# Attention stage: turning the four-group output tile with PE transposes and summing the groups on the Vector engine

A Trainium2 kernel in raw Bass, reviewed for correctness before it was run.

## The reference

~~~python
import numpy as np
import jax
import jax.numpy as jnp
def _softmax(x, axis=-1):
    return jax.nn.softmax(x, axis=axis)
def _gelu(x):
    return jax.nn.gelu(x, approximate=True)
def _silu(x):
    return jax.nn.silu(x)
def _sigmoid(x):
    return jax.nn.sigmoid(x)
def _layernorm(x, axis=-1, eps=1e-05):
    m = jnp.mean(x, axis=axis, keepdims=True)
    v = jnp.var(x, axis=axis, keepdims=True)
    return (x - m) / jnp.sqrt(v + eps)
def _scatter_add(tgt, idx, src, axis=0):
    return tgt.at[idx].add(src)
def _segment_sum(src, seg, n):
    return jax.ops.segment_sum(src, seg, n)
kernel_name = 'mk_prb_d1_jaxref_r4_cf31a5'
def setup_inputs(seed: int=0):
    np.random.seed(seed)
    _w = jnp.asarray
    def _L0_attn_setup():
        import jax, jax.numpy as jnp
        import numpy as np
        NUM_HEADS = 16
        FOCUS_FACTOR = 1.6
        HEAD_REGION = {0: 0, 1: 1, 2: 2}
        def _region_multipliers(seq_len: int, num_heads: int, factor: float) -> jnp.ndarray:
            first_end = max(1, seq_len // 3)
            second_end = max(first_end + 1, 2 * seq_len // 3)
            pos = jnp.arange(seq_len)
            regions = [pos < first_end, (pos >= first_end) & (pos < second_end), pos >= second_end]
            mult = np.ones((num_heads, seq_len), dtype=np.float32)
            mult = jnp.asarray(mult)
            for h, r in HEAD_REGION.items():
                if h < num_heads:
                    mult = mult.at[h].set(1.0 + (factor - 1.0) * regions[r].astype(jnp.float32))
            return mult
        key = jax.random.key(seed)
        k1, k2, k3, k4, k5 = jax.random.split(key, 5)
        B, S, D = (2, 512, 256)
        return {'hidden_states': jax.random.normal(k1, (B, S, D), dtype=jnp.float32), 'c_attn_w': jax.random.normal(k2, (D, 3 * D), dtype=jnp.float32) * 0.02, 'c_attn_b': jax.random.normal(k3, (3 * D,), dtype=jnp.float32) * 0.02, 'c_proj_w': jax.random.normal(k4, (D, D), dtype=jnp.float32) * 0.02, 'c_proj_b': jax.random.normal(k5, (D,), dtype=jnp.float32) * 0.02}
    _L0_attn_in = _L0_attn_setup()
    def _L0_ffn_setup():
        import jax, jax.numpy as jnp
        import numpy as np
        HID, FFN, E, K = (256, 1024, 8, 2)
        CAP_FACTOR = 1.25
        key = jax.random.key(seed)
        k1, k2, k3, k4 = jax.random.split(key, 4)
        B, T = (4, 512)
        x = jax.random.normal(k1, (B, T, HID), dtype=jnp.float32)
        router_w = jax.random.normal(k2, (E, HID), dtype=jnp.float32) * 0.02
        w1 = jax.random.normal(k3, (E, HID, FFN), dtype=jnp.float32) * 0.02
        w2 = jax.random.normal(k4, (E, FFN, HID), dtype=jnp.float32) * 0.02
        return {'x': x, 'router_w': router_w, 'w1': w1, 'w2': w2}
    _L0_ffn_in = _L0_ffn_setup()
    _d = {'L0_attn_hidden_states': _L0_attn_in['hidden_states'], 'L0_attn_c_attn_w': _L0_attn_in['c_attn_w'], 'L0_attn_c_attn_b': _L0_attn_in['c_attn_b'], 'L0_attn_c_proj_w': _L0_attn_in['c_proj_w'], 'L0_attn_c_proj_b': _L0_attn_in['c_proj_b'], 'L0_ffn_router_w': _L0_ffn_in['router_w'], 'L0_ffn_w1': _L0_ffn_in['w1'], 'L0_ffn_w2': _L0_ffn_in['w2']}
    _x0 = _d['L0_attn_hidden_states']
    _d['L0_attn_hidden_states'] = jax.random.normal(jax.random.fold_in(jax.random.key(seed), 1), (1, 4096, 256), dtype=_x0.dtype)
    del _x0
    return _d
def reference(L0_attn_hidden_states, L0_attn_c_attn_w, L0_attn_c_attn_b, L0_attn_c_proj_w, L0_attn_c_proj_b, L0_ffn_router_w, L0_ffn_w1, L0_ffn_w2):
    def _L0_attn_ref(hidden_states, c_attn_w, c_attn_b, c_proj_w, c_proj_b):
        import jax, jax.numpy as jnp
        import numpy as np
        NUM_HEADS = 16
        FOCUS_FACTOR = 1.6
        HEAD_REGION = {0: 0, 1: 1, 2: 2}
        def _region_multipliers(seq_len: int, num_heads: int, factor: float) -> jnp.ndarray:
            first_end = max(1, seq_len // 3)
            second_end = max(first_end + 1, 2 * seq_len // 3)
            pos = jnp.arange(seq_len)
            regions = [pos < first_end, (pos >= first_end) & (pos < second_end), pos >= second_end]
            mult = np.ones((num_heads, seq_len), dtype=np.float32)
            mult = jnp.asarray(mult)
            for h, r in HEAD_REGION.items():
                if h < num_heads:
                    mult = mult.at[h].set(1.0 + (factor - 1.0) * regions[r].astype(jnp.float32))
            return mult
        B, S, D = hidden_states.shape
        H = NUM_HEADS
        hd = D // H
        qkv = hidden_states @ c_attn_w + c_attn_b
        q, k, v = jnp.split(qkv, 3, axis=-1)
        def _reshape(x):
            return x.reshape(B, S, H, hd).transpose(0, 2, 1, 3)
        q, k, v = (_reshape(q), _reshape(k), _reshape(v))
        scores = jnp.einsum('bhqd,bhkd->bhqk', q, k) / jnp.sqrt(jnp.float32(hd))
        causal = jnp.tril(jnp.ones((S, S), dtype=bool))
        mask_value = jnp.finfo(scores.dtype).min
        scores = jnp.where(causal[None, None], scores, mask_value)
        attn = jax.nn.softmax(scores, axis=-1)
        mult = _region_multipliers(S, H, FOCUS_FACTOR)
        scaled = attn * mult[None, :, None, :]
        scaled = scaled / jnp.sum(scaled, axis=-1, keepdims=True)
        div_heads = jnp.zeros((H,), dtype=bool)
        for h in HEAD_REGION:
            if h < H:
                div_heads = div_heads.at[h].set(True)
        attn = jnp.where(div_heads[None, :, None, None], scaled, attn)
        out = jnp.einsum('bhqk,bhkd->bhqd', attn, v)
        out = out.transpose(0, 2, 1, 3).reshape(B, S, D)
        out = out @ c_proj_w + c_proj_b
        return out
    def _L0_ffn_ref(x, router_w, w1, w2):
        import jax, jax.numpy as jnp
        import numpy as np
        HID, FFN, E, K = (256, 1024, 8, 2)
        CAP_FACTOR = 1.25
        B, T, H = x.shape
        N = B * T
        x_flat = x.reshape(N, H)
        C = max(1, int(CAP_FACTOR * N / E * K))
        logits = x_flat @ router_w.T
        probs = jax.nn.softmax(logits, axis=-1)
        top_v, top_i = jax.lax.top_k(probs, K)
        top_v = top_v / jnp.sum(top_v, axis=-1, keepdims=True)
        out = jnp.zeros_like(x_flat)
        for k in range(K):
            eid = top_i[:, k]
            gate = top_v[:, k]
            onehot = jax.nn.one_hot(eid, E, dtype=jnp.int32)
            pos = jnp.take_along_axis(jnp.cumsum(onehot, axis=0), eid[:, None], axis=1)[:, 0] - 1
            keep = pos < C
            slot = jnp.where(keep, eid * C + pos, E * C)
            buf = jnp.zeros((E * C + 1, H), dtype=x.dtype).at[slot].add(x_flat * keep[:, None].astype(x.dtype))
            expert_in = buf[:E * C].reshape(E, C, H)
            h = jax.nn.gelu(jnp.einsum('ech,ehf->ecf', expert_in, w1), approximate=False)
            y = jnp.einsum('ecf,efh->ech', h, w2)
            tok = y.reshape(E * C, H)[jnp.minimum(slot, E * C - 1)]
            out = out + tok * (gate * keep.astype(x.dtype))[:, None]
        return out.reshape(B, T, H)
    x = L0_attn_hidden_states
    xn = _layernorm(x, axis=-1)
    x = x + _L0_attn_ref(xn, L0_attn_c_attn_w, L0_attn_c_attn_b, L0_attn_c_proj_w, L0_attn_c_proj_b) + _L0_ffn_ref(xn, L0_ffn_router_w, L0_ffn_w1, L0_ffn_w2)
    return x
_drawn_inputs = setup_inputs
def setup_inputs(seed=0):
    import zlib
    import numpy as np
    out = dict(_drawn_inputs(seed))
    spreads = {}
    factors = {'L0_attn_c_attn_w': 8.0,
     'L0_attn_c_attn_b': 7.628,
     'L0_attn_c_proj_w': 6.965,
     'L0_attn_c_proj_b': 12.15,
     'L0_ffn_router_w': 3.443,
     'L0_ffn_w1': 3.074,
     'L0_ffn_w2': 2.993}
    for name, (base, spread) in spreads.items():
        noise = np.random.default_rng([zlib.crc32(name.encode()), seed]).standard_normal(out[name].shape)
        drawn = base * np.exp(spread * noise) if base else spread * noise
        out[name] = jnp.asarray(drawn.astype(out[name].dtype))
    for name, factor in factors.items():
        out[name] = (out[name] * factor).astype(out[name].dtype)
    return out
~~~

## The kernel before

This version passed the check below.

Parts that the change does not touch are left out, as marked.

~~~python
import numpy as np
import concourse.bass as bass
from concourse import mybir
P = 128
F32 = mybir.dt.float32
BF16 = mybir.dt.bfloat16
I32 = mybir.dt.int32
ALU = mybir.AluOpType
ACT = mybir.ActivationFunctionType
AX = mybir.AxisListType.X
S, D, H, HD = 4096, 256, 16, 16
E, F, CAP = 8, 1024, 1280
TOPK = 2
NT = S // P
CH = 512
NCH = S // CH
KD = D // P
KF = F // P
VW = HD + 1
NB = 72
JG = 20
NEG = -1.0e37
FAR = float(1 << 20)
EPS = 1e-5
SPLIT = 3
PAIRS = 6
AUG = PAIRS * HD + SPLIT
QUADS = [(qt, b) for qt in range(NCH - 1, -1, -1) for b in range(qt + 1)]
NQ = len(QUADS)
TILES = [(i, c) for c in range(NCH - 1, -1, -1) for i in range(4 * c, NT)]
NTL = len(TILES)
FIRST_EARLY = min(t for t, (i, c) in enumerate(TILES) if c < 2)
START = 1
CREDIT = 2
RING = 3
def const_layout():
    at, cols = {}, 0
    for name, width in (("ident", P), ("tri", P), ("sel", VW), ("mult", 3 * NT), ("eid", E), ("grid", JG),
                        ("block", NB), ("tok", NT), ("scan", TOPK * E * NT), ("maskT", 4 * P), ("maskS", P)):
        at[name] = (cols, width)
        cols += width
    return at, cols
def const_array():
    at, cols = const_layout()
    c = np.zeros((P, cols), np.float32)
    def put(name, value):
        a, w = at[name]
        c[:, a:a + w] = np.broadcast_to(value, (P, w))
    r = np.arange(P)
    put("ident", np.eye(P))
    put("tri", r[:, None] < r[None, :])
    sel = np.zeros((P, VW))
    for g in range(4):
        sel[32 * g + np.arange(VW), np.arange(VW)] = 1.0
    put("sel", sel)
    first, second = S // 3, 2 * S // 3
    pos = r[:, None] + P * np.arange(NT)[None, :]
    regions = [pos < first, (pos >= first) & (pos < second), pos >= second]
    put("mult", np.concatenate([np.float32(1.0) + np.float32(0.6) * g.astype(np.float32) for g in regions], 1))
    put("eid", np.arange(E) - E)
    put("grid", P * np.arange(JG))
    put("block", np.arange(NB))
    put("tok", pos)
    put("scan", (np.arange(TOPK * E * NT) % NT != 0))
    put("maskT", np.where(r[:, None] > np.arange(-3 * P, P)[None, :], NEG, 0.0))
    put("maskS", np.where(r[None, :] > r[:, None], NEG, 0.0))
    return c
def build(nc, x, w_attn, b_attn, b_qk, w_proj, b_proj, w_router, w1, w2, consts, out):
    at, CW = const_layout()
    from contextlib import ExitStack
    ctx = ExitStack()
    with ctx:
        def sb(name, shape, dt=F32, scope=ctx):
            return scope.enter_context(nc.sbuf_tensor(name, shape, dt))
        fresh = []
        def sem(name):
            fresh.append(ctx.enter_context(nc.semaphore(name)))
            return fresh[-1]
        def start_counts(pool):
            for s in fresh:
                pool.sem_inc(s, START)
            fresh.clear()
        def pool_dma_sems(name, n=2):
            return [ctx.enter_context(nc.semaphore(f"{name}{j}")) for j in range(n)]
        def sems(name, n=2):
            return [sem(f"{name}{j}") for j in range(n)]
        x_rows = x.rearrange("a s d -> (a s) d")
        out_rows = out.rearrange("a s d -> (a s) d")
        xn_dram = nc.dram_tensor("xn_scratch", [S, D], F32, kind="Internal").ap()
        qk_dram = nc.dram_tensor("qk_scratch", [2, SPLIT, D, S], BF16, kind="Internal").ap()
        list_dram = nc.dram_tensor("list_scratch", [NB * P, 1], F32, kind="Internal").ap()
        y_dram = nc.dram_tensor("y_scratch", [NB * P, D], F32, kind="Internal").ap()
        cst = sb("cst", [P, CW])
        def con(name):
            a, w = at[name]
            return cst[:, a:a + w]
        ident = con("ident")
        identb = sb("identb", [P, P], BF16)
        maskT = sb("maskT", [P, 4 * P], BF16)
# ... lines 100 to 135 left out
        def stage_tokens():
            scope = ExitStack()
            with scope:
# ... lines 139 to 142 left out
                psT = [scope.enter_context(nc.psum_tensor(f"psT{j}", [P, KD, CH], F32)) for j in range(2)]
                psV = scope.enter_context(nc.psum_tensor("psV", [P, 4, CH], F32))
# ... lines 145 to 154 left out
                def _(sp):
                    sp.dma_start(cst[:], consts).then_inc(s_const, 16)
                    sp.dma_start(wv[:, :, 0:D], w_attn[:, 2 * D:3 * D].rearrange("(k p) n -> p k n", p=P)).then_inc(s_const, 16)
                    sp.dma_start(wv[:, :, D:D + E], w_router.rearrange("(k p) e -> p k e", p=P)).then_inc(s_const, 16)
                    sp.dma_start(bv[:], b_attn[:, 2 * D:3 * D].to_broadcast([P, D])).then_inc(s_const, 16)
                    with sp.Fori(0, NCH // 2) as i:
                        for j in (0, 1):
                            sp.wait_ge(xn_ready[j], START + 4 * i)
                            sp.dma_start(x_st[j], x_blocks[bass.ds(2 * i + j, 1)].rearrange("c p b d -> (c p) b d")).then_inc(x_loaded[j], 16)
                            sp.dma_start(w1_sb[:, :, bass.ds(2 * i + j, 1), :].rearrange("p k e f -> p (k e) f"),
                                         w1_dram[bass.ds(2 * i + j, 1)].rearrange("e p k f -> (e p) k f")).then_inc(w1_loaded, 16)
                    sp.dma_start(wqk[:], w_attn[:, 0:2 * D].rearrange("(k p) n -> p k n", p=P)).then_inc(s_const, 16)
                    sp.dma_start(bqk[:], b_qk).then_inc(s_const, 16)
                    sp.dma_start(wp[:], w_proj.rearrange("(k p) n -> p k n", p=P)).then_inc(s_const, 16)
                    sp.dma_start(bp[:], b_proj.to_broadcast([P, D])).then_inc(s_const, 16)
                @block.gpsimd
                def _(pool):
                    start_counts(pool)
                    pool.memset(ones[:], 1.0).then_inc(s_pool0, 1)
                    pool.memset(eps[:], EPS).then_inc(s_pool0, 1)
                    pool.memset(v_all[:, :, :, HD:VW], 1.0).then_inc(s_pool0, 1)
                    with pool.Fori(0, NCH // 2) as i:
                        for j in (0, 1):
# ... lines 178 to 188 left out
                def _(dve):
                    dve.wait_ge(s_const, START + 64)
                    dve.tensor_copy(identb[:], ident).then_inc(s_vec0, 1)
                    dve.tensor_copy(maskT[:], con("maskT")).then_inc(s_vec0, 1)
                    dve.tensor_copy(maskS[:], con("maskS")).then_inc(s_vec0, 1)
                    def normalize(n, i, j):
                        dve.wait_ge(x_loaded[j], START + 16 * i + 16)
# ... lines 196 to 200 left out
                        dve.wait_ge(std_ready[j], START + i + 1)
                        dve.reciprocal(rstd[j][:], std[j][:]).then_inc(rstd_ready, 1)
                        dve.wait_ge(rstd_ready, START + n + 1)
                        dve.wait_ge(xT_in_psum[j], START + i)
                        dve.wait_ge(xn_stored[j], START + 16 * i)
                        for b in range(4):
                            dve.tensor_scalar(xn_st[j][:, b, :], x_st[j][:, b, :], mv[j][:, b, 0:1],
                                              rstd[j][:, b:b + 1], ALU.subtract, ALU.mult).then_inc(xn_ready[j], 1)
                    def keep_turned(n, i, j):
                        dve.wait_ge(xT_in_psum[j], START + i + 1)
# ... lines 211 to 213 left out
                    def keep_values(n, i, j):
                        dve.wait_ge(v_in_psum, START + n + 1)
                        for b in range(4):
                            dve.tensor_tensor(v_all[:, :, bass.ds(4 * n + b, 1), 0:HD].rearrange("p h b d -> p h (b d)"),
                                              psV[:, b, 0:D].rearrange("p (h d) -> p h d", h=H),
                                              bv[:].rearrange("p (h d) -> p h d", h=H), ALU.add)
                        dve.tensor_copy(logits[:, bass.ds(4 * n, 4), :], psV[:, :, D:D + E]).then_inc(v_out, 1)
                    def both(n, i, j):
                        keep_turned(n, i, j)
# ... lines 223 to 229 left out
                def _(act):
                    act.wait_ge(s_pool0, START + 3)
                    def normalize(n, i, j):
# ... lines 233 to 235 left out
                        act.wait_ge(xn_ready[j], START + 4 * i + 4)
                        act.dma_start(xn_blocks[bass.ds(n, 1)].rearrange("c p b d -> (c p) b d"), xn_st[j]).then_inc(xn_stored[j], 16)
                    def keep_turned(n, i, j):
                        act.wait_ge(xT_in_psum[j], START + i + 1)
# ... lines 240 to 246 left out
                    for j in (0, 1):
                        act.wait_ge(xn_stored[j], START + 16 * (NCH // 2))
                @block.tensor
                def _(pe):
# ... lines 251 to 270 left out
        def stage_queries():
            scope = ExitStack()
            with scope:
# ... lines 274 to 298 left out
                psQ = [scope.enter_context(nc.psum_tensor(f"psQ{q}", [P, CH], F32)) for q in range(2)]
                psR = [scope.enter_context(nc.psum_tensor(f"psR{q}", [P, TOPK, NT, E], F32)) for q in range(2)]
# ... lines 301 to 303 left out
                ONEHOT_LINKS = 11
# ... lines 305 to 310 left out
                def _(sp):
# ... lines 312 to 315 left out
                    with sp.Fori(0, NCH // 2) as m:
# ... lines 317 to 321 left out
                        sp.dma_start(w2_sb[:, bass.ds(E // 2 + m, 1)].rearrange("p e k d -> p (e k) d"),
                                     w2_dram[bass.ds(E // 2 + m, 1)].rearrange("e p k d -> (e p) k d")).then_inc(w2_loaded, 16)
                    for q in range(2):
                        sp.wait_ge(q_stored[q], START + 16 * 2 * NCH)
                @block.gpsimd
                def _(pool):
# ... lines 328 to 331 left out
                    def scatter(i, first=False):
                        for k in range(TOPK):
                            if not first:
                                pool.wait_ge(listed[k], 16 * i)
                            pool.tensor_copy(sidx[k][:], slot_out[:, k, bass.ds(i, 1)]).then_inc(idx_ready, 1)
                            pool.tensor_copy(stok[k][:], con("tok")[:, bass.ds(i, 1)]).then_inc(idx_ready, 1)
                            wait_apart(pool, "pool", idx_ready, START + 4 * i + 2 * k + 2)
                            pool.indirect_dma_start(out=list_dram, out_offset=bass.IndirectOffsetOnAxis(ap=sidx[k][:, 0:1], axis=0),
# ... lines 340 to 364 left out
                def _(dve):
# ... lines 366 to 373 left out
                    SH = [P, NT, E]
# ... lines 375 to 438 left out
                def _(pe):
                    pe.wait_ge(s_const, START + 128)
                    def count():
                        pe.wait_ge(route, START + ONEHOT_LINKS)
                        rows = onehot[:].rearrange("p k b e -> p (k b e)")
                        pe.matmul(psR[0][:].rearrange("p k b e -> p (k b e)"), con("tri"), rows, start=True, stop=True).then_inc(counted, 1)
                        pe.matmul(psR[1][:].rearrange("p k b e -> p (k b e)"), ones[:], rows, start=True, stop=True).then_inc(counted, 1)
                    count()
                    with pe.Fori(0, NCH) as i:
# ... lines 448 to 453 left out
        def stage_experts():
            scope = ExitStack()
            with scope:
# ... lines 457 to 464 left out
                psX = scope.enter_context(nc.psum_tensor("psX", [P, CH], F32))
                psH = scope.enter_context(nc.psum_tensor("psH", [P, F], F32))
                psHT = scope.enter_context(nc.psum_tensor("psHT", [P, KF, P], F32))
                psY = [scope.enter_context(nc.psum_tensor(f"psY{j}", [P, CH], F32)) for j in range(2)]
# ... lines 469 to 474 left out
                NI = NB // 2
                @block.sync
                def _(sp):
                    sp.dma_start(listed_rows[:], list_dram.rearrange("(b p) o -> b (p o)", p=P)).then_inc(list_loaded, 16)
                    with sp.Fori(0, NI) as i:
                        for j in (0, 1):
                            sp.wait_ge(y_ready, START + 2 * i + j + 1)
                            sp.dma_start(y_dram[bass.ds((2 * i + j) * P, P), :], y_sb[j][:]).then_inc(y_stored[j], 16)
                    for j in (0, 1):
                        sp.wait_ge(y_stored[j], START + 16 * NI)
                @block.gpsimd
                def _(pool):
                    start_counts(pool)
                    pool.wait_ge(tokens_ready, START + 1)
                    def gather(i, first=False):
                        for j in (0, 1):
                            if not first:
                                pool.wait_ge(x_turned, START + 2 * i - 1 + j)
                                pool.wait_ge(gathered[j], 16 * i)
                            pool.tensor_copy(gidx[j][:], tokens[:, bass.ds(2 * i + j, 1)]).then_inc(gidx_ready[j], 1)
                            wait_apart(pool, "pool", gidx_ready[j], START + i + 1)
                            pool.indirect_dma_start(out=xg[j][:], out_offset=None, in_=xn_dram,
# ... lines 497 to 538 left out
                def _(pe):
                    pe.wait_ge(list_loaded, START + 16)
                    pe.transpose(psX[:, 0:NB], listed_rows[:], ident[0:NB, 0:NB]).then_inc(list_turned, 1)
                    pe.wait_ge(tokens_ready, START + 1)
                    def turn_x(n, i, j):
# ... lines 544 to 558 left out
                    def turn_h(n):
                        pe.wait_ge(h_ready, START + n + 1)
                        pe.wait_ge(hT_ready, START + n)
                        for k in range(KF):
                            ins = pe.transpose(psHT[:, k, :], h_sb[:, k * P:(k + 1) * P], ident)
                        ins.then_inc(h_turned, 1)
                    def second(n, i, j):
                        expert = pe.value_load(expert_of[0:1, bass.ds(n, 1)], min_val=0, max_val=E - 1)
                        pe.wait_ge(hT_ready, START + n + 1)
                        if j == 0:
# ... lines 569 to 571 left out
                        for k in range(KF):
                            ins = pe.matmul(psY[j][:, 0:D], hT[:, k, :],
                                            w2_sb[:, bass.ds(expert, 1), k, :].rearrange("p e d -> p (e d)"),
                                            start=(k == 0), stop=(k == KF - 1))
                        ins.then_inc(y_in_psum, 1)
                    turn_x(0, 0, 0)
                    pe.wait_ge(w1_loaded, START + 16 * E)
                    first(0, 0)
                    turn_x(1, 0, 1)
                    pe.wait_ge(w2_loaded, START + 16 * E)
                    with pe.Fori(0, NI - 1) as i:
                        for j in (0, 1):
                            turn_h(2 * i + j)
                            first(2 * i + j + 1, 1 - j)
                            second(2 * i + j, i, j)
                            turn_x(2 * i + j + 2, i + 1, j)
                    turn_h(NB - 2)
                    first(NB - 1, 1)
                    second(NB - 2, NI - 1, 0)
                    turn_h(NB - 1)
                    second(NB - 1, NI - 1, 1)
        def stage_attend(attn, side):
            scope = ExitStack()
            with scope:
                qa = [sb(f"qa{j}", [AUG, S], BF16, scope=scope) for j in range(2)]
                ka = [sb(f"ka{j}", [AUG, S], BF16, scope=scope) for j in range(2)]
                vh = [sb(f"vh{j}", [P, NT, 32], scope=scope) for j in range(2)]
                probs = [sb(f"probs{j}", [P, 4, CH], scope=scope) for j in range(2)]
                oT = [sb(f"oT{j}", [P, CH], scope=scope) for j in range(2)]
                rden = sb("rden", [P, 4, 1], scope=scope)
                mxp = sb("mxp", [P, NT, NCH], scope=scope)
                nm = sb("nm", [P, NT], scope=scope)
                nr = sb("nr", [P, NT], scope=scope)
                nm3 = sb("nm3", [P, SPLIT, NT], BF16, scope=scope)
                mT = sb("mT", [SPLIT * NT, P], BF16, scope=scope)
                psS = scope.enter_context(nc.psum_tensor("psS", [P, RING, CH], F32))
                psM = scope.enter_context(nc.psum_tensor("psM", [P, RING, CH], F32))
                psO = scope.enter_context(nc.psum_tensor("psO", [P, CH], F32))
                psN = scope.enter_context(nc.psum_tensor("psN", [P, CH], F32))
                psMT = psN[:].bitcast(BF16)[0:SPLIT * NT, CH:CH + P]
                aug_ones, pads = sem("aug_ones"), sem("pads")
                late_loaded, early_loaded = sems("late_loaded"), sems("early_loaded")
                v_ready = sem("v_ready")
                s_ready, exp_done, pv_done = sem("s_ready"), sem("exp_done"), sem("pv_done")
                o_copied, o_turned, normed, recip = sem("o_copied"), sem("o_turned"), sem("normed"), sem("recip")
                m_ready, m_done, m_chain = sem("m_ready"), sem("m_done"), sem("m_chain")
                negm_ready, negm_turned, negm_copied, negm_loaded = (
                    sem("negm_ready"), sem("negm_turned"), sem("negm_copied"), sem("negm_loaded"))
                yg = [sb(f"yg{k}", [P, D], scope=scope) for k in range(TOPK)]
                xr = sb("xr", [P, D], scope=scope)
                yidx = [sb(f"yidx{k}", [P, 1], I32, scope=scope) for k in range(TOPK)]
                ygate = [sb(f"ygate{k}", [P, 1], scope=scope) for k in range(TOPK)]
                (y_here, xr_here), side_step = pool_dma_sems("side_rows"), sem("side_step")
                SIDE_STEPS = 9
                M_LINKS = 6
                NI = H // 2 - 1
                LATE, EARLY = 3 * 6 * 16, 6 * 16
                block = scope.enter_context(nc.Block())
                def heads(eng, step):
                    with eng.Fori(0, NI) as i:
                        step(2 * i, 0, 2 * i + 1, i)
                        step(2 * i + 1, 1, 2 * i + 2, i)
                    step(H - 2, 0, H - 1, NI)
                    step(H - 1, 1, None, NI)
                def tiles_of(u):
                    n = NQ - 3
                    return range(NTL * min(u, n) // n, NTL * min(u + 1, n) // n)
                def ends_tile(u):
                    return u == NQ - 1 or QUADS[u + 1][0] != QUADS[u][0]
                def places(u):
                    qt, b = QUADS[u]
                    if b < qt or qt == 0:
                        return [(g, 0, CH) for g in range(4)]
                    return [(0, 0, CH), (1, 0, 3 * P), (2, 0, 2 * P), (2, 2 * P, P)]
                widths = [[sum(w for n, _, w in places(u) if n == m) for m in range(places(u)[3][0] + 1)] for u in range(NQ)]
                first_unit = [sum(len(w) for w in widths[:u]) for u in range(NQ + 1)]
                NU = first_unit[NQ]
# ... lines 649 to 651 left out
                def _(sp):
                    def load(g, j, step):
                        cols = slice((3 - step) * 2 * CH, (4 - step) * 2 * CH)
                        f = bass.ds(g * HD, HD)
                        loaded = early_loaded if step == 3 else late_loaded
                        r = 0
                        for which in range(SPLIT):
                            n = SPLIT - which
                            sp.dma_start(qa[j][r:r + n * HD, cols], qk_dram[0, 0:n, f, cols]).then_inc(loaded[j], 16)
                            sp.dma_start(ka[j][r:r + n * HD, cols],
                                         qk_dram[1, which:which + 1, f, cols].to_broadcast([n, HD, 2 * CH])).then_inc(loaded[j], 16)
                            r += n * HD
                    def negm(g, j):
# ... lines 665 to 682 left out
                def _(pool):
                    start_counts(pool)
                    for j in (0, 1):
                        pool.memset(ka[j][PAIRS * HD:AUG, :], 1.0).then_inc(aug_ones, 1)
                    pool.wait_ge(aug_ones, START + 2)
                    for j in (0, 1):
                        pool.memset(vh[j][:, :, VW:32], 0.0).then_inc(pads, 1)
                    pool.wait_ge(pads, START + 2)
                    for g in (0, 1):
                        pool.tensor_copy(vh[g][:, :, 0:VW], v_all[:, g]).then_inc(v_ready, 1)
                    def side_sum(n):
                        at_step = [0]
# ... lines 695 to 698 left out
                        cols = bass.ds(n, 1)
                        pool.dma_start(xr[:], x_rows[bass.ds(n * P, P), :]).then_inc(xr_here, 16)
                        for k in range(TOPK):
                            after(pool.tensor_copy(yidx[k][:], slot_in[:, k, cols]))
# ... lines 703 to 709 left out
                        for k in range(TOPK):
                            after(pool.tensor_scalar(yg[k][:], yg[k][:], ygate[k][:, 0:1], None, ALU.mult))
                        after(pool.tensor_tensor(yg[0][:], yg[0][:], xr[:], ALU.add))
                        after(pool.tensor_tensor(side[:, cols, :].rearrange("p b d -> p (b d)"), yg[0][:], yg[1][:], ALU.add))
                        assert at_step[0] == SIDE_STEPS
                    def step(h, j, g, i):
                        side_sum(2 * h)
                        side_sum(2 * h + 1)
                        if g is not None and not isinstance(g, int):
                            pool.wait_ge(pv_done, START + NQ * h + NQ + CREDIT)
                            pool.tensor_copy(vh[j][:, :, 0:VW], v_all[:, bass.ds(h + 2, 1)].rearrange("p h b d -> p (h b) d")).then_inc(v_ready, 1)
                    heads(pool, step)
                @block.vector
                def _(dve):
                    dve.memset(mxp[:], -3.0e38).then_inc(m_chain, 1)
                    dve.wait_ge(m_chain, START + 1)
                    dve.sem_inc(m_done, RING)
                    def tile(g, t):
                        i, c = TILES[t]
                        w = min(CH, (i + 1) * P - c * CH)
                        dve.wait_ge(m_ready, START + NTL * g + t + 1)
                        dve.tensor_reduce(mxp[:, i, c:c + 1], psM[:, t % RING, 0:w], AX, ALU.max).then_inc(m_done, 1)
                    def finish(g):
                        n = [0]
                        def link(ins):
                            n[0] += 1
                            ins.then_inc(m_chain, 1)
                            dve.wait_ge(m_chain, START + M_LINKS * g + n[0] + 1)
                        dve.wait_ge(m_done, START + NTL * g + NTL + RING)
                        link(dve.tensor_reduce(nm[:], mxp[:], AX, ALU.max))
                        link(dve.tensor_scalar(nm[:], nm[:], -1.0, None, ALU.mult))
                        dve.wait_ge(negm_turned, START + g)
                        link(dve.tensor_copy(nm3[:, 0, :], nm[:]))
                        link(dve.tensor_tensor(nr[:], nm[:], nm3[:, 0, :], ALU.subtract))
                        link(dve.tensor_copy(nm3[:, 1, :], nr[:]))
                        link(dve.tensor_tensor(nm3[:, 2, :], nr[:], nm3[:, 1, :], ALU.subtract))
                        assert n[0] == M_LINKS
                    def keep_negm(g):
                        dve.wait_ge(negm_turned, START + g + 1)
                        dve.wait_ge(negm_loaded, START + 16 * SPLIT * g)
                        dve.tensor_copy(mT[:], psMT).then_inc(negm_copied, 1)
                    def normalize(h, qt, q):
                        dve.wait_ge(o_turned, START + q + 1 + CREDIT)
                        o = psN[:, 0:P].rearrange("p (b d) -> p b d", b=4)
                        dve.reciprocal(rden[:], o[:, :, HD:VW]).then_inc(recip, 1)
                        dve.wait_ge(recip, START + q + 1)
                        dve.tensor_tensor(attn[:, 4 * qt:4 * qt + 4, bass.ds(h * HD, HD)], o[:, :, 0:HD],
                                          rden[:].to_broadcast([P, 4, HD]), ALU.mult).then_inc(normed, 1)
                    for t in range(NTL):
                        tile(0, t)
                    finish(0)
                    keep_negm(0)
                    def step(h, j, g, i):
                        for u in range(NQ + 2):
                            if g is not None and u < NQ:
                                for t in tiles_of(u):
                                    tile(g, t)
                                if u == NQ - 4:
                                    finish(g)
                                if u == NQ - 1:
                                    keep_negm(g)
                            if u >= 2 and ends_tile(u - 2):
                                qt = QUADS[u - 2][0]
                                normalize(h, qt, NCH * h + NCH - 1 - qt)
                    heads(dve, step)
                @block.scalar
                def _(act):
                    act.sem_inc(exp_done, RING)
                    def exps(h, u):
                        for m, w in enumerate(widths[u]):
                            n = first_unit[u] + m
                            act.wait_ge(s_ready, START + NU * h + n + 1)
                            if m == 0:
                                act.wait_ge(pv_done, START + NQ * h + u + 1)
                            act.activation(probs[u % 2][:, m, 0:w], psS[:, n % RING, 0:w], ACT.Exp).then_inc(exp_done, 1)
                    def o_copy(h, u):
                        q = NCH * h + NCH - 1 - QUADS[u][0]
                        act.wait_ge(pv_done, START + NQ * h + u + 1 + CREDIT)
                        act.wait_ge(o_turned, START + q + 1)
                        act.copy(oT[(NCH - 1 - QUADS[u][0]) % 2][:], psO[:]).then_inc(o_copied, 1)
                    def step(h, j, g, i):
                        for u in range(NQ):
# ... lines 792 to 797 left out
                def _(pe):
                    pe.sem_inc(pv_done, CREDIT)
                    pe.sem_inc(o_turned, CREDIT)
                    pe.wait_ge(aug_ones, START + 2)
                    pe.wait_ge(pads, START + 2)
                    def tile(g, jg, t):
# ... lines 804 to 806 left out
                        pe.wait_ge(m_done, START + NTL * g + t + 1)
                        ins = pe.matmul(psM[:, t % RING, 0:w], qa[jg][0:PAIRS * HD, i * P:(i + 1) * P], ka[jg][0:PAIRS * HD, c * CH:c * CH + w],
                                        start=True, stop=not diagonal)
                        if diagonal:
                            ins = pe.matmul(psM[:, t % RING, w - P:w], identb[:], maskS[:], start=False, stop=True)
                        ins.then_inc(m_ready, 1)
                    def scores(h, j, u, g):
                        qt, b = QUADS[u]
                        m, col, w = places(u)[g]
                        n = first_unit[u] + m
                        kb = 4 * b + g
                        if col == 0:
                            pe.wait_ge(exp_done, START + NU * h + before(n) + 1 + RING)
                        out_at = psS[:, n % RING, :]
                        ins = pe.matmul(out_at[:, col:col + w], ka[j][:, kb * P:(kb + 1) * P],
                                        qa[j][:, (qt + 1) * CH - w:(qt + 1) * CH], start=True, stop=b < qt)
                        if b == qt:
                            m = P if w < CH or g == 0 else (g + 1) * P
                            ins = pe.matmul(out_at[:, col:col + m], identb[:], maskT[:, 4 * P - m:4 * P], start=False, stop=True)
                        if col + w == widths[u][places(u)[g][0]]:
                            ins.then_inc(s_ready, 1)
                    def products(h, j, u):
                        qt, b = QUADS[u]
                        pe.wait_ge(exp_done, START + NU * h + first_unit[u + 1] + RING)
                        if b == 0:
                            pe.wait_ge(o_copied, START + NCH * h + NCH - 1 - qt)
                        for g in range(4):
                            m, col, w = places(u)[g]
                            ins = pe.matmul(psO[32 * g:32 * g + 32, CH - w:CH], vh[j][:, 4 * b + g, :],
                                            probs[u % 2][:, m, col:col + w], start=(b == 0), stop=(b == qt),
                                            tile_position=(0, 32 * g))
                        ins.then_inc(pv_done, 1)
                    def turn(h, u, g):
                        qt = QUADS[u][0]
                        q = NCH * h + NCH - 1 - qt
                        pe.wait_ge(o_copied, START + q + 1)
                        pe.wait_ge(normed, START + q)
                        if g is not None:
                            pe.wait_ge(negm_copied, START + g + 1)
                        for b in range(4):
                            ins = pe.matmul(psN[:, 32 * b:32 * b + VW], oT[(NCH - 1 - qt) % 2][:, b * P:(b + 1) * P], con("sel"),
                                            start=True, stop=True)
                        ins.then_inc(o_turned, 1)
                    def turn_negm(g, n):
                        pe.wait_ge(m_chain, START + M_LINKS * g + M_LINKS + 1)
                        pe.wait_ge(normed, START + n)
                        pe.transpose(psMT, nm3[:].rearrange("p c b -> p (c b)"), identb[:]).then_inc(negm_turned, 1)
                    pe.wait_ge(late_loaded[0], START + LATE)
                    pe.wait_ge(early_loaded[0], START + EARLY)
                    for t in range(NTL):
                        tile(0, 0, t)
                    turn_negm(0, 0)
                    def step(h, j, g, i):
                        done = 0
                        for u in range(NQ + 2):
                            tiles = list(tiles_of(u)) if g is not None and u < NQ else []
                            for n in range(4):
                                for t in tiles[n * len(tiles) // 4:(n + 1) * len(tiles) // 4]:
                                    if t == 0:
                                        pe.wait_ge(late_loaded[1 - j], START + LATE * (i + 1 + j))
                                    if t == FIRST_EARLY:
                                        pe.wait_ge(early_loaded[1 - j], START + EARLY * (i + 1 + j))
                                    tile(g, 1 - j, t)
                                if u == 0 and n == 0:
                                    pe.wait_ge(negm_loaded, START + 16 * SPLIT * (h + 1))
                                    pe.wait_ge(v_ready, START + h + 1)
                                if u < NQ:
                                    scores(h, j, u, n)
                            if 1 <= u <= NQ:
                                products(h, j, u - 1)
                            if g is not None and u == NQ - 1:
                                turn_negm(g, NCH * h + done)
                            if u >= 2 and ends_tile(u - 2):
                                turn(h, u - 2, g if u > NQ - 1 else None)
                                done += 1
                    heads(pe, step)
        def stage_output(attn, side):
            scope = ExitStack()
            with scope:
# ... lines 886 to 888 left out
                psA = [scope.enter_context(nc.psum_tensor(f"psA{j}", [P, CH], F32)) for j in range(2)]
                psP = [scope.enter_context(nc.psum_tensor(f"psP{j}", [P, CH], F32)) for j in range(2)]
# ... lines 891 to 894 left out
                NI = NT // 2
                @block.sync
                def _(sp):
                    with sp.Fori(0, NI) as i:
                        for j in (0, 1):
                            sp.wait_ge(res_ready[j], START + i + 1)
                            sp.dma_start(out_rows[bass.ds((2 * i + j) * P, P), :], res[j][:]).then_inc(res_stored[j], 16)
                    for j in (0, 1):
                        sp.wait_ge(res_stored[j], START + 16 * NI)
                @block.gpsimd
                def _(pool):
                    start_counts(pool)
                    with pool.Fori(0, NI) as i:
                        for j in (0, 1):
                            pool.wait_ge(a_turned[j], START + i)
                            pool.tensor_copy(at_st[j][:], attn[:, bass.ds(2 * i + j, 1), :].rearrange("p b d -> p (b d)")).then_inc(staged[j], 1)
                @block.scalar
                def _(act):
# ... lines 913 to 918 left out
                def _(dve):
                    with dve.Fori(0, NI) as i:
                        for j in (0, 1):
                            dve.wait_ge(projected[j], START + i + 1)
                            dve.wait_ge(res_stored[j], START + 16 * i)
                            dve.tensor_tensor(res[j][:], psP[j][:, 0:D], side[:, bass.ds(2 * i + j, 1), :].rearrange("p b d -> p (b d)"),
                                              ALU.add).then_inc(res_ready[j], 1)
                @block.tensor
                def _(pe):
# ... lines 928 to 955 left out
def kernel(L0_attn_hidden_states, L0_attn_c_attn_w, L0_attn_c_attn_b, L0_attn_c_proj_w, L0_attn_c_proj_b,
# ... lines 957 to 966 left out
    args = [nc.dram_tensor(n, a.shape, mybir.dt.from_np(a.dtype), kind="ExternalInput").ap() for n, a in arrays.items()]
    out = nc.dram_tensor("out", (1, S, D), F32, kind="ExternalOutput").ap()
# ... lines 969 to 972 left out
~~~

## The change

Each finished query tile leaves four partial outputs in `psO`, one per 32-partition group. The `sel` matmuls that turned and summed them at once are replaced by four plain PE transposes that fill the `psN` bank. The Vector engine then sums the groups with one `tensor_reduce` into a small SBUF tile, `osum`, from which the reciprocal and the scaled result are taken. PE waits only for `o_summed`, because the bank is free once the sum has been read, and the `sel` constant goes away.

~~~diff
--- before.py
+++ after.py
@@ -34,9 +34,9 @@
 CREDIT = 2
 RING = 3
 def const_layout():
     at, cols = {}, 0
-    for name, width in (("ident", P), ("tri", P), ("sel", VW), ("mult", 3 * NT), ("eid", E), ("grid", JG),
+    for name, width in (("ident", P), ("tri", P), ("mult", 3 * NT), ("eid", E), ("grid", JG),
                         ("block", NB), ("tok", NT), ("scan", TOPK * E * NT), ("maskT", 4 * P), ("maskS", P)):
         at[name] = (cols, width)
         cols += width
     return at, cols
@@ -48,12 +48,8 @@
         c[:, a:a + w] = np.broadcast_to(value, (P, w))
     r = np.arange(P)
     put("ident", np.eye(P))
     put("tri", r[:, None] < r[None, :])
-    sel = np.zeros((P, VW))
-    for g in range(4):
-        sel[32 * g + np.arange(VW), np.arange(VW)] = 1.0
-    put("sel", sel)
     first, second = S // 3, 2 * S // 3
     pos = r[:, None] + P * np.arange(NT)[None, :]
     regions = [pos < first, (pos >= first) & (pos < second), pos >= second]
     put("mult", np.concatenate([np.float32(1.0) + np.float32(0.6) * g.astype(np.float32) for g in regions], 1))
@@ -597,8 +593,9 @@
                 ka = [sb(f"ka{j}", [AUG, S], BF16, scope=scope) for j in range(2)]
                 vh = [sb(f"vh{j}", [P, NT, 32], scope=scope) for j in range(2)]
                 probs = [sb(f"probs{j}", [P, 4, CH], scope=scope) for j in range(2)]
                 oT = [sb(f"oT{j}", [P, CH], scope=scope) for j in range(2)]
+                osum = sb("osum", [P, 4, VW], scope=scope)
                 rden = sb("rden", [P, 4, 1], scope=scope)
                 mxp = sb("mxp", [P, NT, NCH], scope=scope)
                 nm = sb("nm", [P, NT], scope=scope)
                 nr = sb("nr", [P, NT], scope=scope)
@@ -612,9 +609,9 @@
                 aug_ones, pads = sem("aug_ones"), sem("pads")
                 late_loaded, early_loaded = sems("late_loaded"), sems("early_loaded")
                 v_ready = sem("v_ready")
                 s_ready, exp_done, pv_done = sem("s_ready"), sem("exp_done"), sem("pv_done")
-                o_copied, o_turned, normed, recip = sem("o_copied"), sem("o_turned"), sem("normed"), sem("recip")
+                o_copied, o_turned, o_summed, recip = sem("o_copied"), sem("o_turned"), sem("o_summed"), sem("recip")
                 m_ready, m_done, m_chain = sem("m_ready"), sem("m_done"), sem("m_chain")
                 negm_ready, negm_turned, negm_copied, negm_loaded = (
                     sem("negm_ready"), sem("negm_turned"), sem("negm_copied"), sem("negm_loaded"))
                 yg = [sb(f"yg{k}", [P, D], scope=scope) for k in range(TOPK)]
@@ -749,13 +746,15 @@
                         dve.wait_ge(negm_loaded, START + 16 * SPLIT * g)
                         dve.tensor_copy(mT[:], psMT).then_inc(negm_copied, 1)
                     def normalize(h, qt, q):
                         dve.wait_ge(o_turned, START + q + 1 + CREDIT)
-                        o = psN[:, 0:P].rearrange("p (b d) -> p b d", b=4)
-                        dve.reciprocal(rden[:], o[:, :, HD:VW]).then_inc(recip, 1)
+                        groups = psN[:].rearrange("p (b g d) -> p b d g", b=4, g=4)
+                        dve.tensor_reduce(osum[:], groups[:, :, 0:VW, :], AX, ALU.add).then_inc(o_summed, 1)
+                        dve.wait_ge(o_summed, START + q + 1)
+                        dve.reciprocal(rden[:], osum[:, :, HD:VW]).then_inc(recip, 1)
                         dve.wait_ge(recip, START + q + 1)
-                        dve.tensor_tensor(attn[:, 4 * qt:4 * qt + 4, bass.ds(h * HD, HD)], o[:, :, 0:HD],
-                                          rden[:].to_broadcast([P, 4, HD]), ALU.mult).then_inc(normed, 1)
+                        dve.tensor_tensor(attn[:, 4 * qt:4 * qt + 4, bass.ds(h * HD, HD)], osum[:, :, 0:HD],
+                                          rden[:].to_broadcast([P, 4, HD]), ALU.mult)
                     for t in range(NTL):
                         tile(0, t)
                     finish(0)
                     keep_negm(0)
@@ -839,18 +838,17 @@
                     def turn(h, u, g):
                         qt = QUADS[u][0]
                         q = NCH * h + NCH - 1 - qt
                         pe.wait_ge(o_copied, START + q + 1)
-                        pe.wait_ge(normed, START + q)
+                        pe.wait_ge(o_summed, START + q)
                         if g is not None:
                             pe.wait_ge(negm_copied, START + g + 1)
                         for b in range(4):
-                            ins = pe.matmul(psN[:, 32 * b:32 * b + VW], oT[(NCH - 1 - qt) % 2][:, b * P:(b + 1) * P], con("sel"),
-                                            start=True, stop=True)
+                            ins = pe.transpose(psN[:, b * P:(b + 1) * P], oT[(NCH - 1 - qt) % 2][:, b * P:(b + 1) * P], ident)
                         ins.then_inc(o_turned, 1)
                     def turn_negm(g, n):
                         pe.wait_ge(m_chain, START + M_LINKS * g + M_LINKS + 1)
-                        pe.wait_ge(normed, START + n)
+                        pe.wait_ge(o_summed, START + n)
                         pe.transpose(psMT, nm3[:].rearrange("p c b -> p (c b)"), identb[:]).then_inc(negm_turned, 1)
                     pe.wait_ge(late_loaded[0], START + LATE)
                     pe.wait_ge(early_loaded[0], START + EARLY)
                     for t in range(NTL):
~~~

## The check

The check is the build for the chip, then a run in the instruction-level simulator with its race detector on. The run must end, and the outputs must be finite and agree with the reference within bounds. The ways it can end:

A. it passes
B. a data race: two accesses to the same memory (SBUF, PSUM or DRAM) that nothing orders, a PSUM bank conflict among them
C. a semaphore race: a wait that different increments can meet, or an increment or clear that is not ordered with a wait and can change what the wait sees
D. deadlock or hang: instructions wait on each other for ever, whether the build finds the cycle, the simulator stops, or the run times out
E. NaN or inf turns up in an output or on the way
F. wrong values: finite, but they differ from the reference by more than the check allows
G. a read of memory that was never written or still holds another tile's data, or an access out of bounds
H. the build refuses the kernel: no space, an operand or instruction that the hardware rules do not allow, or a check of the builder such as low-precision accumulation
I. the chip stops the program with an error

## The review, before the run

**Layout.** Row `32*g + d` of `oT` becomes column `b*128 + 32*g + d` of `psN`. The view `"p (b g d) -> p b d g"` with b=4, g=4 gives d=32. The slice `0:VW` yields [128, 4, 17, 4], and reducing X gives [128, 4, 17], the shape of `osum`. Column 16 is the denominator, as before. The sum and the transposes are fp32.

**Uninitialised data.** For b == 0, `places` gives full 512-column writes, including qt == 0, so every column of `psO` starts fresh. The rows past 17 in each group come from the zeroed pads of `vh`. `act.copy` fills the whole of `oT`, and the four transposes fill all 512 columns of `psN`.

**`psN` now overlaps `psMT`.** `psMT` is bf16 columns 512..639, which are fp32 columns 256..319. The old turn used only columns 0..127; the new one overwrites these bytes. Tile ends are u = 7, 14, 20, 25, 29, 32, 34, 35, so turns happen at u = 9, 16, 22, 27, 31, 34, 36, 37.
- At u = 35, `done` is 6 and `turn_negm` waits for `o_summed` START+8h+6. All six earlier sums have then read the bank.
- The turns at 36 and 37 get `g` and wait for `negm_copied` START+g+1, so the copy out of `psMT` is finished.
- For the prologue's `psMT`, PE waits for `negm_loaded` START+48*(h+1) at u == 0. That load depends on `mT`, hence on the copy.

**Deadlock.** DVE reaches `keep_negm` at u == 35, after its sixth normalize at u == 34. Six increments meet PE's wait. The seventh normalize comes after the copy, and PE's turn wants exactly that copy. There is no cycle.

**Counts.** `o_summed` rises once per normalize, 8 per head, 128 in all, from START. DVE waits for START+q+1 and PE for START+q. Only DVE increments it after the starting count. The `o_turned` credit still protects the two `oT` buffers.

**PSUM bank.** After the reduce, nothing in normalize reads `psN`. Releasing PE on `o_summed` instead of the final multiply is therefore sound, and PE and DVE never hold the bank together.

**Least trusted: single-buffered `osum`.** The multiply lost its increment. From q = 8h+6 to 8h+7, and throughout the last head, no semaphore path runs from `tensor_tensor` reading `osum` to the next `tensor_reduce` writing it. Elsewhere the tile ring or `negm_copied` gives one. Both instructions are on DVE and the read comes first. The Trainium skill's VectorE page says the next op does not start until the pipeline empties, except that one that is not held starts earlier, and its measured stale cases are reads after writes, not writes after reads. A detector that wants a semaphore even here would report a race.

`rden` is safer: its next write follows the wait for the new `o_summed`, whose increment comes after the old multiply in the DVE queue. Both read-after-write steps are guarded, by `o_summed` and `recip`.

**`attn`.** Its writes go to disjoint slices. It is read only in the next block, and no later wait on `normed` guarded that before either. The block boundary also carries `v_all` in this way.

**Build.** `tensor_reduce` takes one PSUM input with three free dimensions and drops X, as `nm` from `mxp` does. The transposes match fp32 input, identity and output, as in `turn_h`. `osum` adds 272 bytes per partition and `sel` frees 68. Layout and array drop `sel` together, and no visible use remains.

Chances: A 0.72, B 0.18, C 0.02, D 0.02, E 0.01, F 0.02, G 0.01, H 0.02, I 0.00.

Forecast: A

## The result

The version failed with a data race.

~~~text
RaceCondition: Single-core race (core 0)
WRITE(osum) without proper synchronization with prior op READ(osum) which is DVE instruction #772, but this WRITE is only synchronized with DVE instructions through #771.
Prior Instruction I-3725 : DVE TensorTensor out=[dt.float32@attn_set:R[DVE_tmp_3730][[8192, 128], [256, 4], [1, 16]]] in=[dt.float32@osum_set:[[68, 128], [17, 4], [1, 16]], dt.float32@rden_set:[[4, 128], [1, 4], [0, 16]]] op=AluOpType.mult 
Current Instruction I-3735 : DVE TensorReduce wait:S[o_turned]>=R[DVE_tmp_3732] out=[dt.float32@osum_set:[[68, 128], [1, 68]]] in=[dt.float32@psN_set:[[512, 128], [128, 4], [1, 17], [32, 4]]] op=AluOpType.add axis=AxisListType.X  update:S[o_summed]++1
~~~

## The repair

A later version passed the same check. Against the failing version:

~~~diff
--- before.py
+++ after.py
@@ -604,19 +604,20 @@
                 psS = scope.enter_context(nc.psum_tensor("psS", [P, RING, CH], F32))
                 psM = scope.enter_context(nc.psum_tensor("psM", [P, RING, CH], F32))
                 psO = scope.enter_context(nc.psum_tensor("psO", [P, CH], F32))
                 psN = scope.enter_context(nc.psum_tensor("psN", [P, CH], F32))
                 psMT = psN[:].bitcast(BF16)[0:SPLIT * NT, CH:CH + P]
                 aug_ones, pads = sem("aug_ones"), sem("pads")
                 late_loaded, early_loaded = sems("late_loaded"), sems("early_loaded")
                 v_ready = sem("v_ready")
                 s_ready, exp_done, pv_done = sem("s_ready"), sem("exp_done"), sem("pv_done")
-                o_copied, o_turned, o_summed, recip = sem("o_copied"), sem("o_turned"), sem("o_summed"), sem("recip")
+                o_copied, o_turned, o_summed = sem("o_copied"), sem("o_turned"), sem("o_summed")
+                recip, normed = sem("recip"), sem("normed")
                 m_ready, m_done, m_chain = sem("m_ready"), sem("m_done"), sem("m_chain")
                 negm_ready, negm_turned, negm_copied, negm_loaded = (
                     sem("negm_ready"), sem("negm_turned"), sem("negm_copied"), sem("negm_loaded"))
                 yg = [sb(f"yg{k}", [P, D], scope=scope) for k in range(TOPK)]
                 xr = sb("xr", [P, D], scope=scope)
                 yidx = [sb(f"yidx{k}", [P, 1], I32, scope=scope) for k in range(TOPK)]
                 ygate = [sb(f"ygate{k}", [P, 1], scope=scope) for k in range(TOPK)]
                 (y_here, xr_here), side_step = pool_dma_sems("side_rows"), sem("side_step")
                 SIDE_STEPS = 9
@@ -741,25 +742,26 @@
                         link(dve.tensor_copy(nm3[:, 1, :], nr[:]))
                         link(dve.tensor_tensor(nm3[:, 2, :], nr[:], nm3[:, 1, :], ALU.subtract))
                         assert n[0] == M_LINKS
                     def keep_negm(g):
                         dve.wait_ge(negm_turned, START + g + 1)
                         dve.wait_ge(negm_loaded, START + 16 * SPLIT * g)
                         dve.tensor_copy(mT[:], psMT).then_inc(negm_copied, 1)
                     def normalize(h, qt, q):
                         dve.wait_ge(o_turned, START + q + 1 + CREDIT)
+                        dve.wait_ge(normed, START + q)
                         groups = psN[:].rearrange("p (b g d) -> p b d g", b=4, g=4)
                         dve.tensor_reduce(osum[:], groups[:, :, 0:VW, :], AX, ALU.add).then_inc(o_summed, 1)
                         dve.wait_ge(o_summed, START + q + 1)
                         dve.reciprocal(rden[:], osum[:, :, HD:VW]).then_inc(recip, 1)
                         dve.wait_ge(recip, START + q + 1)
                         dve.tensor_tensor(attn[:, 4 * qt:4 * qt + 4, bass.ds(h * HD, HD)], osum[:, :, 0:HD],
-                                          rden[:].to_broadcast([P, 4, HD]), ALU.mult)
+                                          rden[:].to_broadcast([P, 4, HD]), ALU.mult).then_inc(normed, 1)
                     for t in range(NTL):
                         tile(0, t)
                     finish(0)
                     keep_negm(0)
                     def step(h, j, g, i):
                         for u in range(NQ + 2):
                             if g is not None and u < NQ:
                                 for t in tiles_of(u):
                                     tile(g, t)
~~~

## Which parts matter

Each of these was run through the same check:

- only the part of the repair at lines 613 to 613 (from `o_copied, o_turned, o_summed, recip = sem("o_copied"), sem("o_turned")`) of the failing version: failed with a data race, as before
- the repair without its part at lines 750 to 750 (from `groups = psN[:].rearrange("p (b g d) -> p b d g", b=4, g=4)`) of the failing version: failed with a data race, as before
- the repair without its part at lines 756 to 756 (from `rden[:].to_broadcast([P, 4, HD]), ALU.mult)`) of the failing version: deadlocked ("DeadlockException: Deadlock detected! / simulate(): machine quiescent with 9 timeline(s) still parked — deadlock: /   core 0 I-12143: parked on SemWait { wait: SyncWait { sync_type: semaphore, id: 178, ant_name: Some("pv_done"), wait_mode: sem_ge_reg, wait_value: None, wait_reg: Some("Pool_tmp_2319") }, receive_overhead_ns: 8 }")

## Why

The fault is that `osum` is a single buffer and its last reader signals nothing. In the failing `normalize`, the reduce writes `osum` and increments `o_summed`. The reciprocal reads column 16 and increments `recip`. The final multiply reads `osum[:, :, 0:HD]` and ends in `ALU.mult)` with no increment. The next call then waits only for `o_turned` and writes `osum` again.

PE supplies that `o_turned`. Its `turn` waits for `o_copied`, from the Scalar engine, and for `pe.wait_ge(o_summed, START + q)`, which the previous reduce satisfies. The multiply is two DVE instructions later, so this path does not cover it.

The tool's numbers agree. The unordered read is #772, the multiply. The write is ordered only "through #771". The multiply waits on `recip` itself, so #771 fits the reciprocal just before it.

Before the change the edge existed: the multiply incremented `normed`, PE waited for `normed` before turning, and DVE waited for that turn. Moving PE's wait to `o_summed` was sound for `psN`, which nothing in `normalize` reads after the reduce; the copy out of `psMT` has its own wait, `negm_copied`. Dropping `normed` also removed the only unconditional edge back to DVE after the multiply.

Other traffic hides the gap for most pairs. Normalizes fall at u = 9, 16, 22, 27, 31, 34, 36 and 37. Where at least four tiles lie between two of them, `m_done` and `m_ready` carry the order through PE. Between 31 and 34 the `m_chain` waits do as well. Between 34 and 36 `negm_copied` does. From 36 to 37 there are no tiles, and the copy that meets PE's `negm_copied` wait comes before the multiply, so q = 8h+6 to 8h+7 is open. The last head has no tiles at all.

The reported multiply has a register in its `attn` address, so it belongs to the `Fori` body. By the code, the 36 to 37 pair is the only open one there. The message does not give the trip.

The repair has three parts, and the runs show that neither the wait nor the increment works without the other:
- The declaration of `normed` alone still races, since nothing uses it.
- Declaration and increment without `dve.wait_ge(normed, START + q)` still race. An increment that nobody waits for orders nothing.
- Declaration and wait without the increment deadlock.

For the deadlock, take code order first. On DVE the q = 0 multiply should have incremented `normed`, and the wait at the head of the q = 1 call, at u = 16, comes later. That wait needs START+1, and `normed` stays at START. DVE has then reduced tiles 0 to 73. PE has passed the q = 1 turn and reached u = 17, whose tiles are 74 to 77. These are tiles with g = 1, after the 144 of the prologue. Tile 77 needs `m_done` at START+144+78 = START+222, and the count stands at START+3+144+74 = START+221. PE parks before its head's products are done, and Pool's wait for `pv_done` at the end of its first step cannot be met. The tool prints that wait on `pv_done`. The DVE and PE positions are worked from the code; the other eight timelines are not printed.

With all three parts, q = 0 passes at START, and each later call waits until the previous multiply has completed. That is a real order, and the checker is satisfied by it rather than bypassed. Moving `recip` to a second declaration line has no effect of its own. The transposes, the `groups` view, the removal of `sel` and PE's `o_summed` waits are untouched and pass.

Two `osum` buffers in place of the wait were not run.

## On a chip

Nothing shown settles it. The Trainium skill's VectorE page ("VectorE: DVE Perf Modes") measures stale data for same-engine reads after writes without a semaphore and says an instruction that is not held can start before the earlier one has finished, but it reports no measured case of one instruction's write overtaking an earlier instruction's read. If the reduce did overtake, the multiply would scale another query tile's sums and give finite wrong values in `attn`.

## The review in hindsight

The review named the cause and chose another letter. It singled out "single-buffered `osum`", saw that "The multiply lost its increment", and located the open pair "From q = 8h+6 to 8h+7, and throughout the last head", which the code supports.

The step that went wrong is the weight put on "Both instructions are on DVE and the read comes first." The sentence is true, but the review took queue order as enough for a write after a read. It then leaned on what the chip probably does, although the check is a race detector. Its own sentence "A detector that wants a semaphore even here would report a race" described the result.

The code gave a hint before any run. In the version that passed, same-engine reuse on DVE in this stage has a semaphore path even where only an earlier read is at stake. `finish` reads `mxp` under `link`, which waits on `m_chain` before later tiles overwrite it. The old `normed` edge ordered `rden` for its next write through PE. A dropped edge of that kind, with no replacement on some pairs, deserved more than 0.18 for B.

## What to carry to other kernels

When a semaphore is replaced by an earlier one to release a PSUM bank sooner, list every buffer the old one also protected, and any new buffer whose last reader comes after the new signal. Under this check a write after a read on the Vector engine needs a semaphore path from the read's completion to the write, directly or through another engine, or an explicit drain or a block boundary between them; program order alone was reported as a race. Look at the pairs where unrelated traffic stops, such as the tail of a loop body and the last trip. Add the increment and the wait together: one without the other raced or deadlocked here.
